# A change to a kernel

A Trainium2 kernel in raw Bass. Each change is traced through the code before it is run; then its result is given, and at the end why.

## The inputs

From the reference program:

~~~python
kernel_name = 'mk_xattn_ffn_d2_seqx_r8_6875d8'
~~~

The reference program's inputs, by name, type and shape:

~~~text
x: float32 [4, 256, 256]
ctx_2048: float32 [4, 256, 256]
L0_xattn_w: float32 [256]
L0_xattn_u: float32 [256]
L0_ffn_kernel: float32 [256, 256]
L0_ffn_bias: float32 [256]
L1_xattn_ln_w: float32 [256]
L1_xattn_ln_b: float32 [256]
L1_xattn_wq: float32 [2048, 256]
L1_xattn_wq_scale: float32 []
L1_xattn_q_in_scale: float32 [256]
L1_xattn_wqx: float32 [2048, 256]
L1_xattn_wqx_scale: float32 []
L1_xattn_qx_in_scale: float32 [256]
L1_xattn_wk: float32 [1024, 256]
L1_xattn_wk_scale: float32 []
L1_xattn_k_in_scale: float32 [256]
L1_xattn_wv: float32 [1024, 256]
L1_xattn_wv_scale: float32 []
L1_xattn_v_in_scale: float32 [256]
L1_xattn_w_kv_x: float32 [2048, 256]
L1_xattn_qln_w: float32 [128]
L1_xattn_qln_b: float32 [128]
L1_xattn_kln_w: float32 [128]
L1_xattn_kln_b: float32 [128]
L1_xattn_qxln_w: float32 [128]
L1_xattn_qxln_b: float32 [128]
L1_xattn_kxln_w: float32 [128]
L1_xattn_kxln_b: float32 [128]
L1_xattn_wproj: float32 [256, 4096]
L1_xattn_proj_w_scale: float32 []
L1_xattn_proj_in_scale: float32 []
L1_xattn_proj_smooth: float32 [4096]
L1_ffn_conv_w: float32 [256, 2]
L1_ffn_Wq: float32 [256, 128]
L1_ffn_Wk: float32 [256, 128]
L1_ffn_Wv: float32 [256, 256]
L1_ffn_Wg: float32 [256, 256]
L1_ffn_router_w: float32 [16, 16, 2]
L1_ffn_Wout: float32 [256, 256]
~~~

## The kernel

This version passes the check below. Parts that the changes do not touch are left out, as marked.

~~~python
from contextlib import ExitStack
import math
import numpy as np
import concourse.bass as bass
from concourse import mybir
ALU = mybir.AluOpType
ACT = mybir.ActivationFunctionType
F32 = mybir.dt.float32
F32R = mybir.dt.float32r
BF16 = mybir.dt.bfloat16
U16 = mybir.dt.uint16
AX_X = mybir.AxisListType.X
# ... lines 13 to 17 left out
FP8_MAX = 448.0
# ... lines 19 to 22 left out
class Chain:
    def __init__(self, engine, semaphore):
        self.engine, self.semaphore, self.count = engine, semaphore, 0
    def add(self, instruction):
        self.count += 1
        instruction.then_inc(self.semaphore, 1)
        return self.count
    def wait(self, count=None):
        self.engine.wait_ge(self.semaphore, self.count if count is None else count)
def build_program(nc, a, out):
    B, S, D = a["x"].shape
    NT, KT = S // P, D // P
# ... lines 35 to 39 left out
    assert (NT, KT, HPG) == (2, 2, 2) and S == D == 256 and CAT == 2 * HEADS * P
# ... lines 41 to 45 left out
    with main:
# ... lines 47 to 70 left out
        for n, k in rows + scalars + [("in_inverse", 4 * KT), ("pscale", 1)]:
# ... lines 72 to 74 left out
        def vc(name, c=0, n=1):
            o = place[name][0] + c
            return vec[:, o:o + n]
# ... lines 78 to 83 left out
        xh = eb("xh", [P, 4, KT, S], F32R)
        xl = eb("xl", [P, 4, KT, S], F32R)
        vT = [eb(f"vT{i}", [P, KT, S]) for i in range(2)]
        tmp = eb("tmp", [P, 9, KT * (S + 1)])
# ... lines 88 to 94 left out
        catT = eb("catT", [P, CAT // P, S], BF16)
# ... lines 96 to 104 left out
        QT = [eb(f"QT{i}", [P, 2, HPG * S]) for i in range(2)]
        KTt = [eb(f"KTt{i}", [P, 2, S]) for i in range(2)]
        QTh = eb("QTh", [P, 2, HPG * S], BF16)
        KTh = eb("KTh", [P, 2, S], BF16)
# ... lines 109 to 112 left out
        Pt = eb("Pt", [P, 2, NT, HPG * S])
# ... lines 114 to 131 left out
        hT = lb("hT", [P, KT, B, S])
        cv = lb("cv", [P, KT, B, S])
# ... lines 134 to 149 left out
        oT = lb("oT", [P, KT, B, S])
# ... lines 151 to 158 left out
        OX, PX, QX = slot(0), slot(1), slot(2)
        Kk, A2, E2, No, Aw, Ew = (slot(i)[:, :, 0:S] for i in range(3, 9))
        Y = No
        hb, craw = Ew, E2
# ... lines 163 to 167 left out
        pair = 2 * KT * (S + 1)
        y4f, e4f, z4f = (tmp[:, i:i + 2].rearrange("p a n -> p (a n)").bitcast(BF16)[:, 0:4 * KT * S] for i in (3, 5, 7))
        y4 = y4f.rearrange("p (j c n) -> p j c n", j=4, c=KT)
        xq4 = y4
        lnT = PX[:, :, 1:S + 1]
        xqb, xqT = (tmp[:, i].bitcast(BF16)[:, 0:NT * D].rearrange("p (a n) -> p a n", a=2) for i in (3, 4))
        ACT_NORMS, DVE_NORMS = (0, 1, 2, 3), (4, 5)
        GUARD_BANK = ((QB[3], QB[0]), (QB[1], QB[2]))
        def head(t, h):
            return QB[2 * t][:, h * P:(h + 1) * P] if h < 4 else QB[2 * t + 1][:, (h - 4) * 2 * P:(h - 4) * 2 * P + P]
        T3B, P3A, P3B, OT3B, OUT3B = QB[1], (QB[0], QB[2]), QB[3], (QB[1], SB[1]), (OB, XB)
        def rows3(buffer, l):
            return buffer[:, l * NT:(l + 1) * NT]
        def heads(buffer, l):
# ... lines 182 to 188 stand in the diff
            diag_ready st_done exp_done pv_done o_evac cb_ready cq_ready cT2_done catT_evac proj_done x3_ready
            dve_chain act_chain pool_chain pe_chain
            w3_loaded rw_loaded ve3_ready pw3_ready h3_ready h3T_done h3T_evac conv_ready silu_ready proj3_done qkv3_evac
            cs_ready dl_ready ed_ready sq_ready vs_ready sd_ready o_ready th_done head_rstd_ready last_o_ready rotated oT_done oT_evac out_done fin_ready out_stored"""
        s = {n: sem(n) for n in names.split()}
        block = main.enter_context(nc.Block())
        def ahead(u):
            b, g = divmod(u, G)
            b += 1 + (g + 1) // G
            return (b, (g + 1) % G) if b < B else None
        @block.sync
        def _(sp):
            xv = a["x"].rearrange("b (t p) d -> p b t d", p=P)
            cv_ = a["ctx_2048"].rearrange("b (t p) d -> b p t d", p=P)
# ... lines 203 to 229 left out
            for u in range(UNITS):
# ... lines 231 to 237 left out
                if u and ahead(u) and ahead(u)[1] == 0:
                    b = ahead(u)[0]
# ... lines 240 to 254 left out
        def _(pe):
# ... lines 256 to 266 left out
                return [t[:, j * n:(j + 1) * n] for j in range(4)]
            def prepare(b, step):
                if step == 0:
                    pe.wait_ge(s["h_ready"], b + 1)
                    if b == 0:
                        pe.wait_ge(s["consts_ready"], 1)
                        pe.wait_ge(s["rows_loaded"], 16)
                        nc.tensor.transpose(SB[0][:, 0:NROWS], vrow[:], ident[0:NROWS, 0:NROWS]).then_inc(s["rowsT_done"], 1)
                    transposes(cols(XB), [hb[:, t, c * P:(c + 1) * P] for c in range(KT) for t in range(NT)], ident[:],
                               "kT_done", (s["k_evac"], b + 1))
                    pe.wait_ge(s["ctx_loaded"], 16 * (b + 1))
                    transposes(cols(XB), [craw[:, t, c * P:(c + 1) * P] for c in range(KT) for t in range(NT)], ident[:],
                               "cT_done", (s["v_evac"], b + 1))
                if step == 3:
# ... lines 281 to 287 stand in the diff
                    x_free()
                    if b == 0:
                        pe.wait_ge(s["kq_ready"], 1)
                    for t in range(NT):
                        for k in range(KT):
                            last = nc.tensor.matmul(XB[:, t * D:(t + 1) * D], xqT[:, k, t * P:(t + 1) * P], kq[:, k, :],
# ... lines 294 to 300 stand in the diff
            def weights(g, rounds):
                for n in rounds if g < G else ():
                    if n < 4:
                        pe.wait_ge(s["wst_loaded"], 96 * (g + 1))
                        transposes(cols(XB), [wst[:, 2 * n + j, k * P:(k + 1) * P] for k in range(KT) for j in range(2)],
                                   ident[:], "wT_done", (s["w_evac"], 6 * g + n + 1))
                    else:
                        pe.wait_ge(s["wpst_loaded"], 32 * (g + 1))
                        transposes(cols(XB), [wpst[:, o, n - 4, h * P:(h + 1) * P] for h in range(HPG) for o in range(KT)],
                                   ident[:], "pT_done", (s["w_evac"], 6 * g + n + 1))
            def project(u):
                b, g = divmod(u, G)
                if g == 0:
                    pe.wait_ge(s["v_evac"], b + 1)
                if b == 0:
                    pe.wait_ge(s["w_evac"], 6 * g + 4)
                for t in range(NT):
# ... lines 318 to 320 left out
                    ts = slice(t * P, (t + 1) * P)
# ... lines 322 to 331 left out
                    for k in range(KT):
                        last = nc.tensor.matmul(B_[:, 2 * P:4 * P], vT[b % 2][:, k, ts], WC[:, k, g, :],
                                                start=k == 0, stop=k == KT - 1)
                    last.then_inc(s["qkv_done"], 1)
            def turn(u):
                pe.wait_ge(s["norm_dve"], NT * (u + 1))
# ... lines 338 to 344 left out
            def guard(u):
                for x in range(2):
                    pe.wait_ge(s["hi_ready"], 4 * u + 2 + 2 * x)
                    for t in range(NT):
                        o = GUARD_BANK[x][t]
                        for h in range(HPG):
                            last = nc.tensor.matmul(o[:, h * S:(h + 1) * S], QTh[:, x, h * S + t * P:h * S + (t + 1) * P],
                                                    KTh[:, x, :], start=True, stop=True)
                        last.then_inc(s["smax_done"], 1)
# ... lines 354 to 364 left out
            def weigh(u, x, t):
                n = 4 * u + 2 * x + t
                if n:
                    pe.wait_ge(s["o_evac"], n)
                pe.wait_ge(s["exp_done"], 4 * u + 2 * x + 2)
                for h in range(HPG):
                    for k in range(NT):
                        last = nc.tensor.matmul(OB[:, h * (P + 2):h * (P + 2) + P + 1],
                                                Pt[:, x, k, h * S + t * P:h * S + (t + 1) * P], V[u % 2][:, x, k, 0:P + 1],
                                                start=k == 0, stop=k == NT - 1)
                last.then_inc(s["pv_done"], 1)
# ... lines 376 to 383 left out
                            last = nc.tensor.transpose(XBb[:, j * P:(j + 1) * P], c4[:, t, x, h, :], identb[:])
                last.then_inc(s["cT2_done"], 1)
                x_reader.append((s["catT_evac"], u + 1))
            def project_out(b):
                x_free()
                pe.wait_ge(s["w_evac"], 6 * G)
                for t in range(NT):
                    for f in range(CAT // P):
                        last = nc.tensor.matmul(XB[:, t * D:(t + 1) * D], catT[:, f, t * P:(t + 1) * P], WP[:, f, :],
                                                start=f == 0, stop=f == CAT // P - 1)
                last.then_inc(s["proj_done"], 1)
                x_reader.append((s["x3_ready"], b + 1))
            for step in range(8):
# ... lines 397 to 403 stand in the diff
            prepare(1, 0)
            turn(0)
            guard(0)
            def turn_inputs3(l):
                pe.wait_ge(s["h3_ready"], l + 1)
                pe.wait_ge(*(s["h3T_evac"], l) if l else (s["max_ready"], 4 * UNITS))
                for c in range(KT):
                    for t in range(NT):
                        last = nc.tensor.transpose(T3B[:, (c * NT + t) * P:(c * NT + t + 1) * P],
                                                   h3[:, l * NT + t, c * P:(c + 1) * P], ident[:])
                last.then_inc(s["h3T_done"], 1)
            def project3(l, parts=range(NT)):
                if l == 0:
# ... lines 417 to 446 left out
                last.then_inc(s["out_done"], 1)
            for u in range(UNITS - 1):
                b, g = divmod(u, G)
                project(u + 1)
                weights(u + 2, (0,))
                scores(u, 0, 0)
                weights(u + 2, (1,))
                scores(u, 0, 1)
                weights(u + 2, (2,))
                scores(u, 1, 0)
                weights(u + 2, (3,))
                weigh(u, 0, 0)
                weights(u + 2, (4,))
# ... lines 460 to 472 stand in the diff
            u = UNITS - 1
            turn_inputs3(0)
            scores(u, 0, 0)
            turn_inputs3(1)
            scores(u, 0, 1)
            turn_inputs3(2)
            scores(u, 1, 0)
            weigh(u, 0, 0)
            scores(u, 1, 1)
            turn_outputs(u - 1)
            weigh(u, 0, 1)
            weigh(u, 1, 0)
            project3(0, (0,))
            weigh(u, 1, 1)
# ... lines 487 to 498 left out
        def _(act):
            A = nc.scalar.activation
            def prepare_first(b, step):
                if step == 2:
                    if b == 0:
                        act.wait_ge(s["vec_ready"], 1)
                        act.wait_ge(s["vecs_loaded"], 16)
                    act.wait_ge(s["diff_ready"], 3 * b + 1)
                    for c in range(KT):
                        last = A(A2[:, c], A2[:, c], ACT.Exp, bias=vc("L0_xattn_w", c))
                    last.then_inc(s["exp_ready"], 1)
                    act.wait_ge(s["diff_ready"], 3 * b + 2)
                    A(E2, E2, ACT.Exp).then_inc(s["exp_ready"], 1)
                    act.wait_ge(s["diff_ready"], 3 * b + 3)
# ... lines 513 to 518 stand in the diff
                        act.wait_ge(s["kern_loaded"], 16)
                        A(Kabs, kern, ACT.Abs).then_inc(s["kabs_ready"], 1)
                    act.wait_ge(s["kT_done"], b + 1)
# ... lines 522 to 544 stand in the diff
                    for p in range(4):
                        act.wait_ge(s["xq4_ready"], 4 * b + p + 1)
                        for c in range(KT):
                            last = A(xh[:, p, c], xq4[:, p, c], ACT.Copy, scale=vc(IN_SCALES[p], c))
                        last.then_inc(s["xh_ready"], 1)
            def weights(g, rounds):
                for n in rounds if g < G else ():
                    if n < 4:
                        act.wait_ge(s["wT_done"], 4 * g + n + 1)
                        o = WX[:, :, g, 2 * n * P:2 * (n + 1) * P] if n < 3 else WC[:, :, g, :]
                    else:
                        act.wait_ge(s["pT_done"], 2 * g + n - 3)
                        f = ((n - 4) * G + g) * HPG
                        o = WP[:, f:f + HPG, :]
                    A(o, X2, ACT.Copy).then_inc(s["w_evac"], 1)
            def exps(u, x, t):
# ... lines 561 to 564 left out
                A(Pt[:, x, t], SB[n % 2][:], ACT.Exp, scale=SCALE).then_inc(s["exp_done"], 1)
            def values(u, t):
# ... lines 567 to 570 left out
                A(o[:, 0, t, 0:P], QB[2 * t + 1][:, P:2 * P], ACT.Copy, scale=vc("L1_xattn_wv_scale"))
                A(o[:, 1, t, 0:P], QB[2 * t + 1][:, 3 * P:4 * P], ACT.Copy).then_inc(s["v_ready"], 1)
            def normalise(u, t):
                act.wait_ge(s["nb_ready"], NT * u + t + 1)
                for h in ACT_NORMS:
                    last = A(Qn[:, t, h, :], head(t, h), ACT.Identity, scale=rs[:, t, h:h + 1], bias=nb[:, t, h:h + 1])
                last.then_inc(s["norm_act"], 1)
            def evacuate(u, which=range(4)):
                jobs = ((1, QT[u % 2][:, 0, :], QB[0][:], "q"), (2, KTt[u % 2][:, 0, :], QB[1][:, 0:S], "k"),
                        (2, KTt[u % 2][:, 1, :], QB[1][:, S:2 * S], "kx"), (3, QT[u % 2][:, 1, :], QB[2][:], "qx"))
                for n, o, i, name in (jobs[j] for j in which):
                    act.wait_ge(s["tr_done"], 3 * u + n)
                    A(o, i, ACT.Identity, scale=vc(f"L1_xattn_{name}ln_w"), bias=vc(f"L1_xattn_{name}ln_b")
                      ).then_inc(s["qt_evac"], 1)
            def outputs(u):
                g = u % G
                act.wait_ge(s["cT2_done"], u + 1)
                if g == 0 and u:
                    act.wait_ge(s["proj_done"], u // G)
                A(catT[:].rearrange("p (x f) t -> p x f t", x=2)[:, :, g * HPG:(g + 1) * HPG, :].rearrange("p x f t -> p x (f t)"),
                  XBb.rearrange("p (x r) -> p x r", x=2), ACT.Copy).then_inc(s["catT_evac"], 1)
            act.dma_start(vrow[:], a["rows"]).then_inc(s["rows_loaded"], 16)
            act.dma_start(vec[:, NROWS:NROWS + len(scalars)], a["scalars"].partition_broadcast(P)).then_inc(s["vecs_loaded"], 16)
            for step in range(8):
# ... lines 595 to 604 stand in the diff
            values(0, 0)
            values(0, 1)
            prepare(1, 0)
            normalise(0, 0)
            normalise(0, 1)
            evacuate(0)
            def turned3(l):
                act.wait_ge(s["h3T_done"], l + 1)
                A(hT[:, :, l, :], T3B[:].rearrange("p (k t) -> p k t", k=KT), ACT.Copy).then_inc(s["h3T_evac"], 1)
            def silu3(l):
                act.wait_ge(s["conv_ready"], l + 1)
                A(cv[:, :, l, :], cv[:, :, l, :], ACT.Silu).then_inc(s["silu_ready"], 1)
            def projected3(m):
                act.wait_ge(s["proj3_done"], m + 1)
                A_, B_ = P3A[m % 2], P3B
                A(qk[:, m, 0, :], A_[:, 0:D // 2], ACT.Silu).then_inc(s["qkv3_evac"], 1)
                A(qk[:, m, 1, :], A_[:, D // 2:D], ACT.Copy)
                A(v3[:, m, :], A_[:, D:2 * D], ACT.Copy).then_inc(s["qkv3_evac"], 1)
                A(g3[:, m, :], B_[:, 0:D], ACT.Silu).then_inc(s["qkv3_evac"], 1)
            def route3(l):
                act.wait_ge(s["dl_ready"], l + 1)
                A(cf[:, l], cf[:, l], ACT.Tanh, scale=0.5).then_inc(s["th_done"], 1)
            def squares3(l):
                act.wait_ge(s["sq_ready"], l + 1)
                A(rows3(bsq, l), rows3(o3, l), ACT.Square).then_inc(s["vs_ready"], 1)
            def turned_outputs3(l):
                act.wait_ge(s["oT_done"], l + 1)
                A(oT[:, :, l, :], OT3B[l % 2][:].rearrange("p (k t) -> p k t", k=KT), ACT.Copy).then_inc(s["oT_evac"], 1)
# ... lines 633 to 639 stand in the diff
                weights(u + 2, (1,))
                exps(u, 0, 1)
                weights(u + 2, (2,))
                normalise(u + 1, 0)
                normalise(u + 1, 1)
                exps(u, 1, 0)
                weights(u + 2, (3, 4, 5))
                evacuate(u + 1, range(3))
                exps(u, 1, 1)
                evacuate(u + 1, (3,))
                if u >= 1:
                    outputs(u - 1)
                if ahead(u):
                    prepare(*ahead(u))
                    prepare_last(*ahead(u))
# ... lines 655 to 685 left out
            A(r3[:, 0:B - 1], m3[:, 0:B - 1], ACT.Sqrt).then_inc(s["sd_done"], 1)
# ... lines 687 to 690 left out
            A(r3[:, B - 1], m3[:, B - 1], ACT.Sqrt).then_inc(s["sd_done"], 1)
# ... lines 692 to 694 left out
        def _(pool):
            gp = nc.gpsimd
            chain = Chain(pool, s["pool_chain"])
            chain.add(gp.memset(ident[:], 0.0))
            chain.add(gp.memset(onesb[:], 1.0))
            chain.wait(1)
            chain.add(gp.affine_select(out=ident[:], in_=ident[:], compare_op=ALU.not_equal, fill=1.0, base=0,
                                       pattern=[[-1, P]], channel_multiplier=1))
            chain.add(gp.memset(mhalf[:], -0.5))
            for i in range(2):
                chain.add(gp.memset(V[i][:, :, :, P:P + 1], 1.0))
            chain.add(gp.memset(OX[:, :, 0:1], NEG_INF))
            chain.add(gp.memset(PX[:, :, 0:1], 0.0))
            chain.add(gp.memset(QX[:, :, 0:1], 0.0))
            chain.wait()
            chain.add(gp.tensor_copy(identb[:], ident[:]))
            chain.wait()
            gp.memset(ve3[:], 0.0).then_inc(s["consts_ready"], 1) if False else gp.tensor_copy(pw[:, 0, 0:1], ident[:, 0:1]
                ).then_inc(s["consts_ready"], 1)
            def norm(b, n):
                pool.wait_ge(s["ln_var"], 3 * b + n + 1)
                gp.tensor_tensor(lnr[:, n, :], lnv[:, n, :], mhalf[:, 0:NT], ALU.pow).then_inc(s["ln_rstd"], 1)
# ... lines 717 to 732 stand in the diff
                if step == 1:
                    o0, o1 = OX[:, :, 0:S], OX[:, :, 1:S + 1]
                    pool.wait_ge(s["wkv_o_ready"], b + 1)
                    gp.tensor_tensor(A2, o0, o1, ALU.subtract).then_inc(s["diff_ready"], 1)
                    pool.wait_ge(s["cT_done"], b + 1)
                    gp.tensor_tensor(E2, Kk, o1, ALU.subtract).then_inc(s["diff_ready"], 1)
                    pool.wait_ge(s["no_ready"], b + 1)
                    gp.tensor_tensor(Aw, o0, No, ALU.subtract).then_inc(s["diff_ready"], 1)
# ... lines 741 to 747 stand in the diff
                    pool.wait_ge(s["var_ready"], NT * u + t + 1)
                    gp.tensor_tensor(pw[:, t, :], ve[:, t, :], mhalf[:, 0:6], ALU.pow).then_inc(s["pow_ready"], 1)
            def diagonals(u, x):
                pool.wait_ge(s["max_ready"], 4 * u + 2 * x + 2)
                if u >= 2 and x == 0:
                    pool.wait_ge(s["st_done"], 4 * (u - 1))
                gp.tensor_tensor(diag[u % 2][:, x], identb[:].unsqueeze(1).to_broadcast([P, HPG * NT, P]),
                                 nm[u % 2][:, x].rearrange("p h t -> p (h t)").unsqueeze(2).to_broadcast([P, HPG * NT, P]),
                                 ALU.mult).then_inc(s["diag_ready"], 1)
            def smoothed(u, x):
                pool.wait_ge(s["o_evac"], 4 * u + 2 * x + 2)
                if x == 0:
                    pool.wait_ge(s[f"ism{u % 2}_loaded"], 16 * (u // 2 + 1))
                    if u:
                        pool.wait_ge(s["cT2_done"], u)
                c4 = Cb[:].rearrange("p (t x f) -> p t x f", t=NT, x=2)
                gp.tensor_tensor(c4[:, :, x], Cn[:, :, x], ism[:, u % 2, x].unsqueeze(1).to_broadcast([P, NT, HPG * P]),
# ... lines 765 to 770 left out
            def power3(l0, l1, n):
                pool.wait_ge(s["ve3_ready"], n)
                gp.tensor_tensor(pw3[:, l0 * NT:l1 * NT], ve3[:, l0 * NT:l1 * NT], mhalf[:, 0:(l1 - l0) * NT], ALU.pow
                                 ).then_inc(s["pw3_ready"], 1)
            for u in range(UNITS):
# ... lines 776 to 779 left out
                if ahead(u):
                    prepare(*ahead(u))
                if u + 1 < UNITS:
                    powers(u + 1)
                if ahead(u):
                    prepare_last(*ahead(u))
# ... lines 786 to 790 left out
            for l in range(B):
                for j in range(DK3 // 2):
                    ang = np.float32(l) * inv_freq[j]
                    chain.add(gp.memset(cs[:, l, 0, j:j + 1], float(np.cos(ang))))
                    chain.add(gp.memset(cs[:, l, 1, j:j + 1], float(np.sin(ang))))
            chain.wait()
            def rotate3(l):
# ... lines 798 to 804 left out
                for o, x, y in ((r0, x1, cos), (r1, x2, sin), (r2, x2, cos), (r3_, x1, sin)):
                    chain.add(gp.tensor_tensor(o, x, y, ALU.mult))
                chain.wait(chain.count - 2)
                chain.add(gp.tensor_tensor(dst[:, :, 0:half], r0, r1, ALU.subtract))
                chain.wait(chain.count - 1)
                gp.tensor_tensor(dst[:, :, half:DK3], r2, r3_, ALU.add).then_inc(s["rotated"], 1)
                chain.wait()
                pool.wait_ge(s["rotated"], l + 1)
            def gate3(l):
                if l == 0:
                    pool.wait_ge(s["head_rstd_ready"], 1)
                chain.add(gp.tensor_tensor(heads(o3, l), heads(o3, l),
                                           r3[:, l].unsqueeze(2).to_broadcast([P, NT * H3, DV3]), ALU.mult))
                chain.wait()
                gp.tensor_tensor(rows3(o3, l), rows3(o3, l), rows3(g3, l), ALU.mult).then_inc(s["o_ready"], 1)
# ... lines 820 to 827 left out
        def _(dve):
            v = nc.vector
            ch = Chain(dve, s["dve_chain"])
            def link(ins):
                ch.add(ins)
                ch.wait()
            def ln_stats(b, n, eps_mul, eps_add):
                for t in range(NT):
                    ch.add(v.bn_stats(lnst[:, t, :], xs[:, b, t, :]))
                ch.wait()
                for t in range(NT):
                    ch.add(v.bn_aggr(lnm[:, n, t, :], lnst[:, t, :]))
                ch.wait()
                v.tensor_scalar(lnv[:, n, :], lnm[:, n, :, 1], eps_mul, eps_add, ALU.mult, ALU.add).then_inc(s["ln_var"], 1)
            def ln_apply(b, n, done):
                dve.wait_ge(s["ln_rstd"], 3 * b + n + 1)
                for t in range(NT):
                    last = v.tensor_scalar(hb[:, t, :], xs[:, b, t, :], lnm[:, n, t, 0:1], lnr[:, n, t:t + 1],
                                           ALU.subtract, ALU.mult)
# ... lines 847 to 849 left out
            def scale_of(amax, scale, inverse, n):
                link(v.tensor_scalar(inverse, amax, 0.0, None, ALU.is_equal))
                link(v.scalar_tensor_tensor(out=scale, in0=amax, scalar=1.0 / QMAX, in1=inverse, op0=ALU.mult, op1=ALU.add))
                link(v.reciprocal(inverse, scale))
            def prepare(b, step):
# ... lines 855 to 857 left out
                if step == 1:
                    if b == 0:
                        dve.wait_ge(s["consts_ready"], 1)
                        dve.wait_ge(s["rowsT_done"], 1)
                        v.tensor_copy(vec[:, 0:NROWS], SB[0][:, 0:NROWS]).then_inc(s["vec_ready"], 1)
                        dve.wait_ge(s["vec_ready"], 1)
                    dve.wait_ge(s["k_evac"], b + 1)
                    for c in range(KT):
                        last = v.tensor_tensor_scan(OX[:, c, 1:S + 1], vc("L0_xattn_w", c).to_broadcast([P, S]), Kk[:, c, :],
                                                    NEG_INF, ALU.add, ALU.max)
                        if c < KT - 1:
                            ch.add(last)
                    last.then_inc(s["wkv_o_ready"], 1)
                    ch.wait()
                    dve.wait_ge(s["wkv_o_ready"], b + 1)
                    for c in range(KT):
                        last = v.scalar_tensor_tensor(out=No[:, c], in0=Kk[:, c], scalar=vc("L0_xattn_u", c),
                                                      in1=OX[:, c, 0:S], op0=ALU.add, op1=ALU.max)
                        if c < KT - 1:
# ... lines 877 to 892 stand in the diff
                                                      in1=skb[:], op0=ALU.mult, op1=ALU.mult)
                        if t < NT - 1:
                            ch.add(last)
                    last.then_inc(s["ffn_read"], 1)
                    dve.wait_ge(s["ffn_read"], b + 1)
                    link(v.tensor_tensor(hb, hb, bqb[:].unsqueeze(1).to_broadcast([P, NT, D]), ALU.add))
# ... lines 899 to 917 stand in the diff
                dve.wait_ge(s["bias_loaded"], 16)
                link(v.tensor_reduce(fq[:, 0, 0:1], bqb[:], AX_X, ALU.max, apply_absolute_value=True))
                scale_of(fq[:, 0, 0:1], fq[:, 1, 0:1], fq[:, 2, 0:1], 1)
                link(v.tensor_scalar(bqb[:], bqb[:], fq[:, 2, 0:1], None, ALU.mult))
                link(v.tensor_scalar(bqb[:], bqb[:], ROUND, -ROUND, ALU.add, ALU.add))
                link(v.tensor_scalar(bqb[:], bqb[:], fq[:, 1, 0:1], None, ALU.mult))
                dve.wait_ge(s["smooth_loaded"], 16)
                v.reciprocal(smooth_inv[:], smooth[:]).then_inc(s["smooth_inverted"], 1)
                dve.wait_ge(s["kall_ready"], 1)
                link(v.tensor_scalar(Kz[:, 0], skb[:], 0.0, None, ALU.is_equal))
                link(v.scalar_tensor_tensor(out=skb[:], in0=skb[:], scalar=1.0 / QMAX, in1=Kz[:, 0], op0=ALU.mult,
                                            op1=ALU.add))
                link(v.reciprocal(Kz[:, 0], skb[:]))
# ... lines 931 to 934 left out
                for p in range(4):
                    ch.add(v.reciprocal(vc("in_inverse", p * KT, KT), vc(IN_SCALES[p], 0, KT)))
                for j, n in enumerate(("wq", "wq", "wqx", "wqx", "wk")):
                    ch.add(v.tensor_copy(wsc[:, j:j + 1], vc(f"L1_xattn_{n}_scale")))
                ch.add(v.memset(wsc[:, 5:6], 1.0))
                ch.add(v.tensor_tensor(vc("pscale"), vc("L1_xattn_proj_w_scale"), vc("L1_xattn_proj_in_scale"), ALU.mult))
                ch.wait()
                v.tensor_tensor(ws2[:], wsc[:], wsc[:], ALU.mult).then_inc(s["inv_ready"], 1)
                dve.wait_ge(s["inv_ready"], 1)
            def prepare_next(b, step):
                if step == 0:
                    ln_apply(b, 0, "h_ready")
                if step == 2:
                    dve.wait_ge(s["exp_ready"], 4 * b + 2)
# ... lines 949 to 961 stand in the diff
                    link(v.tensor_scalar(hb, hb, ROUND, -ROUND, ALU.add, ALU.add))
                    for t in range(NT):
                        ch.add(v.scalar_tensor_tensor(out=xs[:, b, t, :], in0=hb[:, t, :], scalar=fq[:, 4, t:t + 1],
# ... lines 965 to 976 stand in the diff
                    for c in range(KT):
                        last = v.scalar_tensor_tensor(out=Ew[:, c], in0=Kk[:, c], scalar=vc("L0_xattn_u", c),
                                                      in1=No[:, c], op0=ALU.add, op1=ALU.subtract)
                        if c < KT - 1:
                            ch.add(last)
                    last.then_inc(s["ew_ready"], 1)
                if step == 2:
                    dve.wait_ge(s["ev_ready"], b + 1)
                    for c in range(KT):
                        last = v.tensor_tensor_scan(PX[:, c, 1:S + 1], A2[:, c], No[:, c], 0.0, ALU.mult, ALU.add)
                        if c < KT - 1:
                            ch.add(last)
# ... lines 989 to 1004 stand in the diff
                    dve.wait_ge(s["xh_ready"], 4 * b + p + 1)
                    for c in range(KT):
                        last = v.scalar_tensor_tensor(out=xl[:, p, c], in0=xq4[:, p, c], scalar=vc(IN_SCALES[p], c),
                                                      in1=xh[:, p, c].bitcast(F32), op0=ALU.mult, op1=ALU.subtract)
                        if c < KT - 1:
                            ch.add(last)
                    last.then_inc(s["xl_ready"], 1)
            def fp8_step(f, e):
                link(v.tensor_scalar(e.bitcast(U16), f.bitcast(U16), EXP_BITS, None, ALU.bitwise_and))
                link(v.tensor_scalar(e, e, FP8_TINY, FP8_SHIFT, ALU.max, ALU.mult))
            def stats(u, t):
                for n, heads in ((1, (0, 1, 2, 3)), (2, (4, 5))):
                    dve.wait_ge(s["qkv_done"], 4 * u + 2 * t + n)
# ... lines 1018 to 1021 left out
                ch.wait()
                for h in range(6):
                    ch.add(v.bn_aggr(mv[:, t, h, :], st6[:, t, h, :]))
                ch.wait()
                link(v.tensor_tensor(ve[:, t], mv[:, t, :, 1], ws2[:], ALU.mult))
                v.tensor_scalar(ve[:, t], ve[:, t], EPS, None, ALU.add).then_inc(s["var_ready"], 1)
            def normalise(u, t):
# ... lines 1029 to 1032 left out
                for h in DVE_NORMS:
                    last = v.tensor_scalar(Qn[:, t, h, :], head(t, h), mv[:, t, h, 0:1], rs[:, t, h:h + 1],
                                           ALU.subtract, ALU.mult)
                    if h != DVE_NORMS[-1]:
                        ch.add(last)
                    else:
                        last.then_inc(s["norm_dve"], 1)
# ... lines 1040 to 1059 left out
            def outputs(u, x, t):
# ... lines 1061 to 1067 left out
                link(v.reciprocal(ro[:, x, t, :], o[:, :, P]))
                v.tensor_tensor(Cn[:, t, x, :].rearrange("p (h c) -> p h c", h=HPG), o[:, :, 0:P],
                                ro[:, x, t, :].unsqueeze(2).to_broadcast([P, HPG, P]), ALU.mult).then_inc(s["o_evac"], 1)
            def quantise(u):
                dve.wait_ge(s["cb_ready"], 2 * (u + 1))
                link(v.tensor_scalar(Cb[:], Cb[:], FP8_MAX, -FP8_MAX, ALU.min, ALU.max))
                fp8_step(Cb[:], Ce)
            def quantise_rest(u):
                link(v.tensor_tensor(Cz, Cb[:], Ce, ALU.add))
                v.tensor_tensor(Cb[:], Cz, Ce, ALU.subtract).then_inc(s["cq_ready"], 1)
            def residual(b):
                dve.wait_ge(s["proj_done"], b + 1)
                v.scalar_tensor_tensor(out=xs[:, b], in0=X2, scalar=vc("pscale"), in1=xs[:, b], op0=ALU.mult, op1=ALU.add
# ... lines 1081 to 1098 left out
            def stats3(l0, l1):
# ... lines 1100 to 1103 left out
                ch.wait()
                for m in ms:
                    ch.add(v.bn_aggr(mv3[:, m, :], st3[:, m, :]))
                ch.wait()
                v.tensor_scalar(ve3[:, l0 * NT:l1 * NT], mv3[:, l0 * NT:l1 * NT, 1], EPS, None, ALU.add).then_inc(s["ve3_ready"], 1)
            def normalise3(l0, l1, n):
                dve.wait_ge(s["pw3_ready"], n)
                for m in range(l0 * NT, l1 * NT):
                    last = v.tensor_scalar(h3[:, m, :], xs[:, m // NT, m % NT, :], mv3[:, m, 0:1], pw3[:, m:m + 1],
                                           ALU.subtract, ALU.mult)
# ... lines 1114 to 1117 left out
            def convolve3(l):
                dve.wait_ge(s["h3T_evac"], l + 1)
                for c in range(KT):
                    now, before = vc(f"conv{c}", 1), vc(f"conv{c}", 0)
# ... lines 1122 to 1139 left out
            def attend3(l):
# ... lines 1141 to 1150 left out
                ch.add(v.reciprocal(cnt[:], cnt[:]))
# ... lines 1152 to 1163 left out
            def centre3(l):
                link(v.tensor_reduce(m3[:, l], heads(o3, l), AX_X, ALU.add))
                link(v.tensor_scalar(m3[:, l], m3[:, l], 1.0 / DV3, None, ALU.mult))
                v.tensor_tensor(heads(o3, l), heads(o3, l), m3[:, l].unsqueeze(2).to_broadcast([P, n3, DV3]), ALU.subtract
# ... lines 1168 to 1173 left out
            def gate3(l):
                dve.wait_ge(s["sd_done"], 2)
                link(v.reciprocal(r3[:, l], r3[:, l]))
# ... lines 1177 to 1182 left out
            for u in range(UNITS - 1):
                b, g = divmod(u, G)
                if ahead(u):
                    prepare(*ahead(u))
# ... lines 1187 to 1191 left out
                if ahead(u):
                    prepare_next(*ahead(u))
# ... lines 1194 to 1201 left out
                if ahead(u):
                    prepare_late(*ahead(u))
# ... lines 1204 to 1206 left out
                if ahead(u):
                    low_halves(*ahead(u), 0)
                outputs(u, 1, 0)
                maxima(u + 1, (1,))
                if ahead(u):
                    low_halves(*ahead(u), 1)
# ... lines 1213 to 1215 left out
                if ahead(u):
                    low_halves(*ahead(u), 2)
                    low_halves(*ahead(u), 3)
# ... lines 1219 to 1225 left out
            ch.add(v.tensor_tensor(rwd[:], rw[:, :, 0], rw[:, :, 1], ALU.subtract))
# ... lines 1227 to 1248 left out
            dve.wait_ge(s["sd_done"], 1)
            v.reciprocal(r3[:, 0:B - 1], r3[:, 0:B - 1]).then_inc(s["head_rstd_ready"], 1)
# ... lines 1251 to 1284 left out
~~~

## The check

Each version is built for the chip and then run in the instruction-level simulator with its race detector on. The run must end, and the outputs must be finite and agree with the reference within bounds. A version can fail by a data race, a semaphore race, a deadlock, NaN or inf, wrong values, a read of memory that it has not written, or a refusal by the build. The simulator fills memory that was never written with NaN and refuses most reads of bytes that still belong to an earlier tile.

## Change 1, to the kernel above

~~~diff
--- before.py
+++ after.py
@@ -182,7 +182,7 @@
             return rows3(buffer, l).rearrange("p t (h d) -> p (t h) d", d=DV3)
         names = """consts_ready vecs_loaded x_loaded ctx_loaded kern_loaded bias_loaded smooth_loaded
             smooth_inverted smooth_stored ism0_loaded ism1_loaded x_rest_loaded wst_loaded wpst_loaded
-            ln_var ln_rstd rows_loaded rowsT_done vec_ready sd_done h1_ready kall_ready inv_ready norm_dve h_ready kT_done k_evac cT_done v_evac wkv_o_ready no_ready ew_ready ev_ready p_ready ap_ready num_ready diff_ready exp_ready y_ready yT_done x1_ready
+            ln_var ln_rstd rows_loaded rowsT_done vec_ready sd_done h1_ready kall_ready inv_ready norm_dve h_ready kT_done k_evac cT_done v_evac wkv_o_ready no_ready ew_ready ev_ready p_ready ap_ready den_ready diff_ready exp_ready y_ready yT_done x1_ready
             xq_ready xqT_done xqT_evac ffn_done ffn_read z_ready zT_done lnT_evac y4_ready xq4_ready xh_ready xl_ready
             kabs_ready kmax_ready kq_ready wT_done w_evac pT_done
             qkv_done v_ready var_ready pow_ready nb_ready norm_act tr_done qt_evac hi_ready smax_done max_ready
@@ -281,7 +281,7 @@
                     pe.wait_ge(s["y_ready"], b + 1)
                     transposes(cols(XB), [Y[:, c, t * P:(t + 1) * P] for t in range(NT) for c in range(KT)], ident[:],
                                "yT_done", (s["x1_ready"], b + 1))
-                if step == 5:
+                if step == 4:
                     pe.wait_ge(s["xq_ready"], b + 1)
                     transposes(cols(XBb), [xqb[:, t, c * P:(c + 1) * P] for c in range(KT) for t in range(NT)], identb[:],
                                "xqT_done", (s["xqT_evac"], b + 1))
@@ -294,7 +294,7 @@
                                                     start=k == 0, stop=k == KT - 1)
                     last.then_inc(s["ffn_done"], 1)
                     x_reader.append((s["ffn_read"], b + 1))
-                if step == 6:
+                if step == 5:
                     pe.wait_ge(s["z_ready"], b + 1)
                     transposes(cols(XB), [hb[:, t, c * P:(c + 1) * P] for c in range(KT) for t in range(NT)], ident[:],
                                "zT_done", (s["lnT_evac"], b + 1))
@@ -397,7 +397,7 @@
                 if step == 3:
                     weights(0, range(6))
                     weights(1, range(4))
-                if step == 6:
+                if step == 5:
                     weights(1, (4, 5))
                 prepare(0, step)
             project(0)
@@ -460,13 +460,13 @@
                 scores(u, 1, 1)
                 weights(u + 2, (5,))
                 turn(u + 1)
+                weigh(u, 0, 1)
+                guard(u + 1)
+                weigh(u, 1, 0)
                 if u >= 1:
                     turn_outputs(u - 1)
                 if ahead(u):
                     prepare(*ahead(u))
-                weigh(u, 0, 1)
-                guard(u + 1)
-                weigh(u, 1, 0)
                 weigh(u, 1, 1)
                 if g == 0 and u:
                     project_out(b - 1)
@@ -513,6 +513,15 @@
                     A(Aw, Aw, ACT.Exp).then_inc(s["exp_ready"], 1)
                     act.wait_ge(s["ew_ready"], b + 1)
                     A(Ew, Ew, ACT.Exp).then_inc(s["exp_ready"], 1)
+            def over_scales(b, step, ps):
+                if step == 6:
+                    act.wait_ge(s["lnT_evac"], b + 1)
+                    if b == 0:
+                        act.wait_ge(s["inv_ready"], 1)
+                    for p in ps:
+                        for c in range(KT):
+                            last = A(y4[:, p, c], lnT[:, c], ACT.Copy, scale=vc("in_inverse", p * KT + c))
+                        last.then_inc(s["y4_ready"], 1)
             def prepare(b, step):
                 if step == 0:
                     if b == 0:
@@ -522,23 +531,15 @@
                     A(Kk, X2, ACT.Copy).then_inc(s["k_evac"], 1)
                     act.wait_ge(s["cT_done"], b + 1)
                     A(vT[b % 2][:], X2, ACT.Copy).then_inc(s["v_evac"], 1)
-                if step == 5:
+                if step == 4:
                     act.wait_ge(s["xqT_done"], b + 1)
                     A(xqT, XBb[:, 0:KT * S].rearrange("p (k t) -> p k t", k=KT), ACT.Copy).then_inc(s["xqT_evac"], 1)
-                if step == 6:
+                if step == 5:
                     act.wait_ge(s["zT_done"], b + 1)
                     for c in range(KT):
                         last = A(lnT[:, c], X2[:, c], ACT.Identity, scale=vc("L1_xattn_ln_w", c), bias=vc("L1_xattn_ln_b", c))
                     last.then_inc(s["lnT_evac"], 1)
             def prepare_last(b, step):
-                if step == 6:
-                    act.wait_ge(s["lnT_evac"], b + 1)
-                    if b == 0:
-                        act.wait_ge(s["inv_ready"], 1)
-                    for p in range(4):
-                        for c in range(KT):
-                            last = A(y4[:, p, c], lnT[:, c], ACT.Copy, scale=vc("in_inverse", p * KT + c))
-                        last.then_inc(s["y4_ready"], 1)
                 if step == 7:
                     if b:
                         act.wait_ge(s["qkv_done"], 4 * G * b)
@@ -595,10 +596,11 @@
                 if step == 2:
                     weights(0, range(3))
                 prepare_first(0, step)
+                over_scales(0, step, range(4))
                 if step == 2:
                     weights(0, range(3, 6))
                     weights(1, range(4))
-                if step == 6:
+                if step == 5:
                     weights(1, (4, 5))
                 prepare(0, step)
                 prepare_last(0, step)
@@ -633,7 +635,10 @@
             for u in range(UNITS - 1):
                 if ahead(u):
                     prepare_first(*ahead(u))
+                    over_scales(*ahead(u), (0, 1))
                 values(u + 1, 0)
+                if ahead(u):
+                    over_scales(*ahead(u), (2, 3))
                 values(u + 1, 1)
                 weights(u + 2, (0,))
                 exps(u, 0, 0)
@@ -717,16 +722,6 @@
             def prepare(b, step):
                 if step == 0:
                     norm(b, 0)
-                if step == 2:
-                    pool.wait_ge(s["exp_ready"], 4 * b + 4)
-                    pool.wait_ge(s["v_evac"], b + 1)
-                    gp.tensor_tensor(No, E2, vT[b % 2][:], ALU.mult).then_inc(s["ev_ready"], 1)
-                if step == 3:
-                    pool.wait_ge(s["p_ready"], b + 1)
-                    chain.add(gp.tensor_tensor(No, Ew, vT[b % 2][:], ALU.mult))
-                    chain.wait()
-                    pool.wait_ge(s["ap_ready"], b + 1)
-                    gp.tensor_tensor(A2, A2, No, ALU.add).then_inc(s["num_ready"], 1)
                 if step == 4:
                     norm(b, 1)
             def prepare_last(b, step):
@@ -741,7 +736,19 @@
                     if b == 0:
                         pool.wait_ge(s["kmax_ready"], 1)
                         gp.partition_all_reduce(skb[:], kmax, P, RMAX).then_inc(s["kall_ready"], 1)
-                if step == 6:
+                if step == 2:
+                    vt = vT[b % 2][:]
+                    pool.wait_ge(s["exp_ready"], 4 * b + 4)
+                    pool.wait_ge(s["v_evac"], b + 1)
+                    gp.tensor_tensor(No, E2, vt, ALU.mult).then_inc(s["ev_ready"], 1)
+                    pool.wait_ge(s["p_ready"], b + 1)
+                    chain.add(gp.tensor_tensor(E2, Aw, QX[:, :, 0:S], ALU.mult))
+                    chain.add(gp.tensor_tensor(No, Ew, vt, ALU.mult))
+                    chain.wait(chain.count - 1)
+                    gp.tensor_tensor(E2, E2, Ew, ALU.add).then_inc(s["den_ready"], 1)
+                    chain.wait()
+                    gp.tensor_tensor(A2, Aw, PX[:, :, 0:S], ALU.mult).then_inc(s["ap_ready"], 1)
+                if step == 5:
                     norm(b, 2)
             def powers(u):
                 for t in range(NT):
@@ -877,16 +884,16 @@
                             ch.add(last)
                     last.then_inc(s["no_ready"], 1)
                 if step == 3:
-                    ch.add(v.tensor_tensor(E2, Aw, QX[:, :, 0:S], ALU.mult))
-                    v.tensor_tensor(A2, Aw, PX[:, :, 0:S], ALU.mult).then_inc(s["ap_ready"], 1)
-                    ch.wait()
-                    link(v.tensor_tensor(E2, E2, Ew, ALU.add))
+                    dve.wait_ge(s["den_ready"], b + 1)
+                    ch.add(v.reciprocal(E2[:, 0], E2[:, 0]))
+                    dve.wait_ge(s["ap_ready"], b + 1)
+                    ch.add(v.tensor_tensor(A2, A2, No, ALU.add))
                 if step == 4:
                     dve.wait_ge(s["yT_done"], b + 1)
                     v.tensor_tensor(xs[:, b], xs[:, b], X2, ALU.add).then_inc(s["x1_ready"], 1)
                     dve.wait_ge(s["x1_ready"], b + 1)
                     ln_stats(b, 1, 1.0, EPS)
-                if step == 6:
+                if step == 5:
                     dve.wait_ge(s["ffn_done"], b + 1)
                     for t in range(NT):
                         last = v.scalar_tensor_tensor(out=hb[:, t, :], in0=XB[:, t * D:(t + 1) * D], scalar=fq[:, 1, t:t + 1],
@@ -899,19 +906,26 @@
                     link(v.tensor_reduce(fq[:, 3, :], hb, AX_X, ALU.max))
                     link(v.tensor_scalar(fq[:, 3, :], fq[:, 3, :], 0.0, None, ALU.max))
                     scale_of(fq[:, 3, :], fq[:, 4, :], fq[:, 5, :], NT)
-                if step == 7:
-                    n = KT * S
+                if step == 6:
                     for p in range(4) if b == 0 else ():
-                        dve.wait_ge(s["y4_ready"], p + 1)
-                        f, e, z = (i[:, p * n:(p + 1) * n] for i in (y4f, e4f, z4f))
-                        link(v.tensor_scalar(f, f, FP8_MAX, -FP8_MAX, ALU.min, ALU.max))
-                        fp8_step(f, e)
-                        link(v.tensor_tensor(z, f, e, ALU.add))
-                        v.tensor_tensor(f, z, e, ALU.subtract).then_inc(s["xq4_ready"], 1)
+                        fp8_begin(b, (p,))
+                        fp8_end(b, (p,))
                     if b:
-                        dve.wait_ge(s["y4_ready"], 4 * (b + 1))
-                        link(v.tensor_scalar(y4f, y4f, FP8_MAX, -FP8_MAX, ALU.min, ALU.max))
-                        fp8_step(y4f, e4f)
+                        fp8_begin(b, (0, 1))
+            def fp8_places(ps):
+                js = slice(ps[0] * KT * S, (ps[-1] + 1) * KT * S)
+                return y4f[:, js], e4f[:, js], z4f[:, js]
+            def fp8_begin(b, ps):
+                dve.wait_ge(s["y4_ready"], 4 * b + ps[-1] + 1)
+                f, e, z = fp8_places(ps)
+                link(v.tensor_scalar(f, f, FP8_MAX, -FP8_MAX, ALU.min, ALU.max))
+                fp8_step(f, e)
+            def fp8_end(b, ps):
+                f, e, z = fp8_places(ps)
+                link(v.tensor_tensor(z, f, e, ALU.add))
+                for p in ps:
+                    f, e, z = fp8_places((p,))
+                    v.tensor_tensor(f, z, e, ALU.subtract).then_inc(s["xq4_ready"], 1)
             def constants():
                 dve.wait_ge(s["kabs_ready"], 1)
                 v.tensor_tensor(kmax, Kabs[:, 0], Kabs[:, 1], ALU.max).then_inc(s["kmax_ready"], 1)
@@ -949,13 +963,13 @@
                     for c in range(KT):
                         ch.add(v.tensor_tensor_scan(QX[:, c, 1:S + 1], A2[:, c], E2[:, c], 0.0, ALU.mult, ALU.add))
                 if step == 3:
-                    ch.add(v.reciprocal(Aw[:, 0], E2[:, 0]))
+                    ch.add(v.reciprocal(E2[:, 1], E2[:, 1]))
                 if step == 4:
                     ln_apply(b, 1, "h1_ready")
                     dve.wait_ge(s["h1_ready"], b + 1)
                     link(v.tensor_reduce(fq[:, 0, :], hb, AX_X, ALU.max, apply_absolute_value=True))
                     scale_of(fq[:, 0, :], fq[:, 1, :], fq[:, 2, :], NT)
-                if step == 6:
+                if step == 5:
                     for t in range(NT):
                         ch.add(v.tensor_scalar(hb[:, t, :], hb[:, t, :], 0.0, fq[:, 5, t:t + 1], ALU.max, ALU.mult))
                     ch.wait()
@@ -965,12 +979,8 @@
                                                       in1=xs[:, b, t, :], op0=ALU.mult, op1=ALU.add))
                     ch.wait()
                     ln_stats(b, 2, 1.0 + EPS, EPS * EPS)
-                if step == 7 and b:
-                    n = KT * S
-                    link(v.tensor_tensor(z4f, y4f, e4f, ALU.add))
-                    for p in range(4):
-                        js = slice(p * n, (p + 1) * n)
-                        v.tensor_tensor(y4f[:, js], z4f[:, js], e4f[:, js], ALU.subtract).then_inc(s["xq4_ready"], 1)
+                if step == 6 and b:
+                    fp8_end(b, (0, 1))
             def prepare_late(b, step):
                 if step == 1:
                     dve.wait_ge(s["no_ready"], b + 1)
@@ -989,16 +999,18 @@
                     last.then_inc(s["p_ready"], 1)
                     dve.wait_ge(s["p_ready"], b + 1)
                 if step == 3:
-                    link(v.reciprocal(Aw[:, 1], E2[:, 1]))
-                    dve.wait_ge(s["num_ready"], b + 1)
-                    v.tensor_tensor(Y, A2, Aw, ALU.mult).then_inc(s["y_ready"], 1)
+                    ch.wait()
+                    v.tensor_tensor(Y, A2, E2, ALU.mult).then_inc(s["y_ready"], 1)
                 if step == 4:
                     for t in range(NT):
                         ch.add(v.tensor_scalar(hb[:, t, :], hb[:, t, :], fq[:, 2, t:t + 1], ROUND, ALU.mult, ALU.add))
                     ch.wait()
                     v.tensor_scalar(xqb, hb, -ROUND, None, ALU.add).then_inc(s["xq_ready"], 1)
-                if step == 6:
+                if step == 5:
                     ln_apply(b, 2, "z_ready")
+                if step == 6 and b:
+                    fp8_begin(b, (2, 3))
+                    fp8_end(b, (2, 3))
             def low_halves(b, step, p):
                 if step == 7:
                     dve.wait_ge(s["xq4_ready"], 4 * b + p + 1)
~~~

### Trace

1. Hunks in order.
 - Names: `num_ready` goes, `den_ready` comes.
 - PE `prepare`: the xq/FFN block moves from step 5 to 4, the z block from 6 to 5. Setup `weights(1, (4, 5))` moves to step 5.
 - PE unit loop: `turn_outputs(u-1)` and `prepare` now follow `weigh(u,0,1)`, `guard(u+1)`, `weigh(u,1,0)`.
 - ACT: `over_scales(b, step, ps)` takes the y4 writes out of `prepare_last` step 6 and runs at the unit's start, split (0,1) and (2,3). xqT is evacuated at step 4, lnT at 5.
 - Pool: old steps 2 and 3 become one block in `prepare_last` step 2, touching No, E2, A2, Aw, Ew, QX, PX. `norm(b,2)` moves to step 5.
 - DVE: step 3 takes reciprocals in E2 and adds No to A2. FFN read goes to step 5, fp8 to step 6, split into `fp8_begin`/`fp8_end`.

2. Pool arithmetic. Pool waits for `exp_ready` 4b+4 (A2, E2, Aw and Ew all exponentiated) and `v_evac` b+1, then forms No = E2·v and raises `ev_ready`. After `p_ready` b+1 it forms E2 = Aw·QX (chain n+1) and No = Ew·v (n+2). `chain.wait(chain.count - 1)` waits for n+1, then E2 += Ew raises `den_ready`. `chain.wait()` waits for n+2, then A2 = Aw·PX raises `ap_ready`. The DVE forms 1/E2, A2 + No and Y = A2·E2. The result is (Aw·PX + Ew·v)/(Aw·QX + Ew), the same fraction as before. Operands are fp32 SBUF tensors, [P,2,256], legal on Pool.

3. Does `p_ready` protect what Pool overwrites? E2 and A2 are read by the QX scans, A2 and No by the PX scans. `p_ready` sits on the last PX scan, and VectorE is a strict FIFO in the Trainium skill. The old Pool block also rewrote all of No after `p_ready` alone, though the c=0 scan signals only the chain; so the check already takes a later DVE completion as covering earlier scans. Pool's own first read of E2 and write of No are finished too, since the DVE passed `ev_ready` before the PX scans.

4. Are the DVE reads covered? `den_ready` covers E2 before `reciprocal(E2[:, 0])`. `ap_ready` covers A2, and No as well, because its product was waited for before the A2 instruction issued. The two reciprocals and the add are all `ch.add`; `ch.wait()` at late step 3 precedes `Y = A2·E2`. Y aliases No, whose reader, the add, is in that chain. Later overwriters (hb over Ew, lnT over PX) follow these waits.

5. Can Pool's wait for `p_ready` inside `prepare_last`, after `powers(u + 1)`, deadlock? `powers(u + 1)` needs `var_ready` from DVE stats before late step 2. The old `norm(b,2)` stood in `prepare_last` behind the same powers, and DVE late step 6 (`ln_apply`) needed it, so the stats precede `prepare_late`. Pool's tail (lines 786 to 790) is left out. A `smoothed(u,1)` there would need `outputs(u,1,·)`, printed after `prepare_late`, so `quantise(u)` cannot precede it. A `diagonals(u+1,1)` needs `maxima(u + 1, (1,))`, also later. No printed dependence turns back.

6. Setup: Pool step 1 for b=0 waits `kmax_ready`, raised by DVE `constants()`, whose call is left out. In the old order Pool step 1 preceded step 2's `ev_ready`, which DVE late step 2 awaited. So `constants()` must begin before late step 2, which puts `kq_ready` (needed by PE step 4) and `inv_ready` (needed by ACT step 6) early enough. This matters because DVE step 6 now waits for `y4_ready` one step sooner. Its fq columns are also written before step 4 uses them.

7. Pipeline renumbering. DVE late 4 raises `xq_ready`; PE step 4 transposes, ACT step 4 evacuates, PE runs the FFN; DVE `prepare` 5 waits `ffn_done`. Next 5 raises `ln_var` 3b+3, Pool `prepare_last` 5 raises `ln_rstd` 3b+3, late 5 raises `z_ready`, PE 5 transposes, ACT 5 writes lnT. ACT `over_scales` 6 waits `lnT_evac`. Each consumer follows its producer. Setup bank XB: PE order is y, xq, FFN, weights(1,4/5), z; ACT evacuates xqT at 4, then weights, then lnT. The weights' wait on `ffn_read` is met by DVE prepare 5.

8. fp8 places. 2048 bf16 are 4096 B over two 2056 B slots (4112 B). y4 lies on slots 3–4, e4 on 5–6, z4 on 7–8. Does y4 at step 6 hit xqb/xqT still in use? Their last readers are PE step 4 instructions; `ffn_done`, `z_ready`, `zT_done`, `lnT_evac` lead to the write. z4 over hb follows `zT_done` through `y4_ready`. For b=1, begin (0,1) waits 4+1+1=6 and begin (2,3) waits 8; ACT raises 6 at the unit's start and 8 after `values(u+1,0)`. Each pair's add is linked before the per-p subtracts. `xq4_ready` still rises in p order by 4 a batch, so step 7's waits hold. The helper names are defined before any call runs.

9. PE reorder. X-bank order stays weights(5), turn_outputs, prepare, project_out, which matches ACT: weights, `outputs(u-1)`, `prepare`. Do `weigh(u,0,1)`, `guard`, `weigh(u,1,0)` need anything now issued after them? They wait on `o_evac`, `exp_done`, `hi_ready`. ACT's `exps(u,1,1)` and evacuations precede `outputs(u-1)` in its queue. DVE early, next and late steps take PE `prepare` results from the previous unit only (k, yT, ffn). `smoothed(u,0)` waits `cT2_done` u, but its product feeds only quantise(u). OB, QB and XB uses are distinct.

10. Remaining: `num_ready` has no printed user left. SP's craw load onto E2 has its waits left out; the last E2 use in a batch moves earlier, from step 7 to 6, with the same `xq4_ready` counts.

11. Weighing: no fault stands. The riskiest new access is Pool's overwrite of E2 and A2 after the DVE scans, closed by `pool.wait_ge(s["p_ready"], b + 1)`; the next is the changed Pool blocking, closed by the old code's own order. The forecast is a pass, with left-out loop lines as the residual risk.

Verdict before the run: it passes the check (chance of passing: 86 in 100).

### Result

The version passed the check.

## Why change 1 passed

A near version failed with a data race:

~~~text
RaceCondition: Single-core race (core 0)
WRITE(tmp) without proper synchronization with prior op READ(tmp) which is Pool instruction #28, but this WRITE is only synchronized with Pool instructions through #27.
Prior Instruction I-6331 :  PL TensorTensor wait:S[pool_chain]>=12 out=[dt.float32@tmp_set+2056:[[4626, 128], [257, 2], [1, 256]]] in=[dt.float32@tmp_set+3598:[[4626, 128], [257, 2], [1, 256]], dt.float32@tmp_set+514:[[4626, 128], [257, 2], [1, 256]]] op=AluOpType.mult  update:S[ap_ready]++1
Current Instruction I-7050 : DVE Reciprocal wait:S[den_ready]>=1 out=[dt.float32@tmp_set+3598:[[4626, 128], [1, 256]]] in=[dt.float32@tmp_set+2570:[[4626, 128], [1, 256]]]  update:S[dve_chain]++1
~~~

From that version to this one:

~~~diff
--- before.py
+++ after.py
@@ -886,5 +886,5 @@
                 if step == 3:
                     dve.wait_ge(s["den_ready"], b + 1)
-                    ch.add(v.reciprocal(Aw[:, 0], E2[:, 0]))
+                    ch.add(v.reciprocal(E2[:, 0], E2[:, 0]))
                     dve.wait_ge(s["ap_ready"], b + 1)
                     ch.add(v.tensor_tensor(A2, A2, No, ALU.add))
@@ -964,5 +964,5 @@
                         ch.add(v.tensor_tensor_scan(QX[:, c, 1:S + 1], A2[:, c], E2[:, c], 0.0, ALU.mult, ALU.add))
                 if step == 3:
-                    ch.add(v.reciprocal(Aw[:, 1], E2[:, 1]))
+                    ch.add(v.reciprocal(E2[:, 1], E2[:, 1]))
                 if step == 4:
                     ln_apply(b, 1, "h1_ready")
@@ -1001,5 +1001,5 @@
                 if step == 3:
                     ch.wait()
-                    v.tensor_tensor(Y, A2, Aw, ALU.mult).then_inc(s["y_ready"], 1)
+                    v.tensor_tensor(Y, A2, E2, ALU.mult).then_inc(s["y_ready"], 1)
                 if step == 4:
                     for t in range(NT):
~~~

The sharpest point is `dve.wait_ge(s["den_ready"], b + 1)`: it lets the DVE start while Pool still has one multiply outstanding. That multiply, `gp.tensor_tensor(A2, Aw, PX[:, :, 0:S], ALU.mult)`, reads Aw and signals only `ap_ready`.

The near version wrote `v.reciprocal(Aw[:, 0], E2[:, 0])` straight after the `den_ready` wait. Its message names this pair. I-6331 reads offset 3598 (7 × 514, slot 7, Aw) and updates `ap_ready`; I-7050 waits `den_ready>=1` and writes 3598. The wait reaches Pool instruction #27, and the read is #28.

In this version `ch.add(v.reciprocal(E2[:, 0], E2[:, 0]))` works in place. Pool's last access to E2 is `gp.tensor_tensor(E2, E2, Ew, ALU.add)`, the instruction that raises `den_ready`, and the pending multiply touches only A2, Aw and PX. The add into A2 waits for `ap_ready`, and the E2[:, 1] reciprocal comes after that wait. `Y` then multiplies by E2 behind `ch.wait()`.

Before the change, the DVE itself read Aw, earlier in its own queue, so no cross-engine wait was needed.

The rule, from code and message: a semaphore raised by a Pool compute instruction covers Pool's compute work through that instruction, not a later one.

The trace in hindsight. Step 4 decided it: `den_ready` covers E2, and `ap_ready` covers A2 and No. Step 11 ranked Pool's overwrite behind `p_ready` as the riskiest access; the near run shows a narrower one, the reciprocal's destination. Step 4 closed that access but did not remark that Aw is still being read after `den_ready`.

Steps 5, 6, 9 and 10 leaned on left-out lines: Pool's loop tail, the call of `constants()`, the consumers of Cb, and the waits of the craw load. The pass settles these for the simulator: no deadlock and no race were reported there. It settles nothing about the chip.

To carry over. When work moves to another engine and is split over two semaphores, list for each early-wait consumer every buffer it writes, and check that no producer instruction after the awaited one still reads that buffer.
